# A change to a kernel

A Trainium2 kernel in raw Bass for eight cores. Each change is traced through the code before it is run; then its result is given, and at the end why.

## The inputs

From the reference program:

~~~python
kernel_name = 'mk_macaron_d1_jaxref_1024_b3c9ea'
~~~

The reference program's inputs, by name, type and shape, before any split over the cores:

~~~text
L0_attn_x: float32 [8, 2048, 1024]
L0_attn_w_qkv: float32 [3072, 1024]
L0_attn_b_qkv: float32 [3072]
L0_attn_w_out: float32 [1024, 1024]
L0_attn_b_out: float32 [1024]
L0_ffn_wqkv: float32 [2, 1024, 1536]
L0_ffn_q_scale: float32 [2, 64]
L0_ffn_k_scale: float32 [2, 64]
L0_ffn_wo: float32 [2, 512, 1024]
L0_ffn_ln_g: float32 [2, 1024]
L0_ffn_ln_b: float32 [2, 1024]
L0_ffn_w1: float32 [2, 1024, 5460]
L0_ffn_b1: float32 [2, 5460]
L0_ffn_w2: float32 [2, 2730, 1024]
L0_ffn_b2: float32 [2, 1024]
~~~

## The kernel

This version passes the check below. Parts that the changes do not touch are left out, as marked.

~~~python
import numpy as np
import ml_dtypes
from contextlib import ExitStack
import concourse.bass as bass
import concourse.mybir as mybir
from concourse.bass_utils import run_bass_kernel_spmd
F32 = mybir.dt.float32
BF16 = mybir.dt.bfloat16
AF = mybir.ActivationFunctionType
ALU = mybir.AluOpType
AX = mybir.AxisListType
BF = ml_dtypes.bfloat16
T = 2048
D = 1024
NT = 16
NF = 8
FH = 8
FDH = 64
WIN = 512
HID = 2730
NH = 22
QK_SCALE = 8.0
LH = 16
QN = 4
ST_LN0 = 0
ST_RES = 5
ST_LIN = 6
ST_LN2 = 7
ST_FIN = 12
def st_attn(cl):
    return (1 if cl < 2 else 4) + 2 * cl
def st_mlp(cl):
    return st_attn(cl) + 1
# ... lines 34 to 53 left out
def mask_t_ffn():
    out = np.zeros((128, 5 * 128), np.float32)
    u = np.arange(128)[:, None]
    rr = np.arange(128)[None, :]
    for c, age in enumerate((4, 2, 0, 3, 1)):
        qk = 128 * age + rr - u
        out[:, c * 128:(c + 1) * 128] = ((qk >= 0) & (qk <= WIN)).astype(np.float32)
    return out.astype(BF)
def mask_t_lin():
    k = np.arange(128)[:, None]
    q = np.arange(128)[None, :]
    return (k <= q).astype(np.float32).astype(BF)
def wj_of(j):
    return min(128, HID - 128 * j)
LSTEPS = 4 * NF
LWB = 3
LCH = ([("qk", 16 + i) for i in range(4)] + [("qk", 0), ("qk", 8)] + [("qk", 20 + i) for i in range(4)] + [("qk", 1), ("qk", 9)])
for _p in range(NF):
    LCH += [("o", _p)] + ([("qk", _p + 2), ("qk", _p + 10)] if _p < 6 else [])
def lin_pt_order():
    uses = [("w", 0), ("w", 1), ("ln", 0), ("w", 2), ("w", 3), ("ln", 1), ("ln", 2), ("ln", 3)]
# ... lines 75 to 86 left out
def lin_chunks(st):
    lo = 12 + 3 * min(st, 6) + (1 if st == 7 else 0)
    return list(range(lo, lo + (3 if st < 6 else 1))) if st < NF else []
PT_ORD = lin_pt_order()
W1B = 4
UNITS = [(j, 0) for j in range(3)] + [(j, 1) for j in range(3)] + [(j, th) for j in range(3, NH) for th in range(2)]
NU = len(UNITS)
LN_TILE = {1: (2, 0), 2: (2, 2), 4: (3, 0), 5: (3, 2)}
def unit_end(nw):
    return nw // NH * NU + UNITS.index((nw % NH, 1)) + 1
def ktiles(t):
    return list(range(max(t % 2, t - 4), t + 1, 2)) + list(range(max(1 - t % 2, t - 3), t, 2))
def keven(t):
    return min(3, t // 2 + 1)
def s_count(i):
    cl, r = i // (NT * FH), i % (NT * FH)
    return 2 * (i + 1) - cl * FH - min(r + 1, FH)
class Region:
    def __init__(self, nc, base, tag):
        self.nc, self.off, self.tag = nc, base, tag
    def put(self, name, shape, dtype):
        size = int(np.prod(shape[1:])) * np.dtype(mybir.dt.np(dtype)).itemsize
        t = self.nc.alloc_sbuf_tensor_at(f"{self.tag}_{name}", list(shape), dtype, offset=self.off)
        self.off += (size + 31) & ~31
        return t
SEMS = """const cpp cmask b1z
xio0 xio1 xio2 lnsq lnred lnvar lnln lnrs lnout spill yout
wqkv wo qsr cst0 cst1 cst2 cst3 mkt a_xc a_cast a_xT a_xs a_q a_k a_v a_sq a_ssq a_ln a_rn a_c2 a_add a_mul a_qkT a_qk qsw0 qsw1 ksw0 ksw1 a_vc
a_S a_mx a_ex a_pT a_at a_av a_avc a_rc a_nrm a_oT a_of a_wo res
m_st m_sh0 m_sh1 m_sh2 m_sh3 m_var m_ln m_rs nrmA nrmB nT ln2d ln2a bnd w1_0 w1_1 w1_2 w1_3 w2 mm1 gelu h2 mm2 m_res b2in b2hi b2lo b2out
abr aor l_vb l_init l_wst0 l_wst1 l_wst2 l_ptw l_pt l_a l_ae l_qk l_at l_atm l_ds l_S l_Sb0 l_Sb l_av l_nr l_rc l_otm
l_vp l_v l_out l_res l_var l_ln l_rs l_nrm
vch x1in fin""".split()
class MK:
    def __init__(self):
        self.es = ExitStack()
        self.nc = bass.Bass("TRN2", target_bir_lowering=False)
        self.declare()
        self.place()
        nc = self.nc
        with nc.Block() as blk:
            blk.sync(self.sp)
            blk.tensor(self.pe)
            blk.vector(self.dve)
            blk.scalar(self.act)
            blk.gpsimd(self.pool)
    def din(self, name, shape, dtype):
        return self.nc.dram_tensor(name, list(shape), dtype, kind="ExternalInput").ap()
    def declare(self):
# ... lines 136 to 156 left out
        self.y = nc.dram_tensor("y", [T, D], F32, kind="ExternalOutput").ap()
        self.x2_spill = nc.dram_tensor("x2spill", [T, D], F32, kind="Internal").ap()
        self.b2hl = nc.dram_tensor("b2hl", [2, 2, D], BF16, kind="Internal").ap()
        self.sems = {n: self.es.enter_context(nc.semaphore("s_" + n)) for n in SEMS}
    def place(self):
# ... lines 162 to 179 left out
        a = Region(nc, work, "a")
        self.wqkv = a.put("wqkv", [128, NF, 1536], BF16)
        self.wo = a.put("wo", [128, 4, 1024], BF16)
        self.cs = a.put("cs", [128, 4, NT * 64], BF16)
        m = Region(nc, work, "m")
        self.w1b = m.put("w1b", [128, W1B, NF, 256], BF16)
        self.nrm = m.put("nrm", [128, 4, D], BF16)
        if m.off != work + 24576:
            raise ValueError("w1b and nrm lie under wqkv")
        self.ln2 = m.put("ln2", [128, NF, 1025], BF16)
        a.off = m.off
        self.qsb = a.put("qsb", [128, 2, 2, 64], BF16)
        m.off = a.off
        n = Region(nc, m.off, "n")
        self.xio = n.put("xio", [128, 3, D], F32)
        self.b2f = n.put("b2f", [2, D], F32)
        self.b2h = n.put("b2h", [2, 2, D], BF16)
        self.cq = a.put("cq", [128, 2, 2, NT * 64], BF16)
        self.kf = a.put("kf", [128, 4, 2, T // 2], BF16)
        self.v1 = a.put("v1", [128, NT, FH * 65], BF16)
        self.xs = a.put("xs", [128, 2, NF, 129], BF16)
        self.cast = a.put("cast", [128, 2, D], BF16)
        self.qf = a.put("qf", [128, 2, 512], BF16)
        self.qfs = a.put("qfs", [128, 2, 512], BF16)
        self.kst = a.put("kst", [128, 512], BF16)
        self.ex = a.put("ex", [128, 2, 640], BF16)
        self.at = a.put("at", [128, 2, 640], BF16)
        self.mx = a.put("mx", [128, 8], F32)
        self.c1 = a.put("c1", [128, 1024], F32)
        self.c2 = a.put("c2", [128, 1024], F32)
        self.qs = a.put("qs", [128, 1024], F32)
        self.qpb = a.put("qpb", [128, 1024], BF16)
        self.rn = a.put("rn", [128, 2, 3, 16], F32)
        self.avs = a.put("avs", [128, 2, FH, 65], F32)
        self.rcb = a.put("rcb", [128, 2, FH], F32)
        self.otm = a.put("otm", [128, 512], BF16)
        self.ofm = a.put("ofm", [128, 512], BF16)
        self.Q = m.put("Q", [128, 4, NT, 2], F32)
        self.bst = m.put("bst", [128, 2, 12], F32)
        self.mu = m.put("mu", [128, 4, 8], F32)
        self.rs = m.put("rs", [128, 4, 8], F32)
        self.dif = m.put("dif", [128, 4, 8], F32)
        self.bnd = m.put("bnd", [128, NF, 1], BF16)
# ... lines 223 to 251 left out
        self.PS = es.enter_context(nc.psum_tensor("PS", [128, 4096], F32))
        self.bank = bank = [self.PS[:, 512 * i:512 * (i + 1)] for i in range(8)]
        self.tb = [b.bitcast(BF16) for b in bank]
        self.PT = self.tb[7]
        self.sreg = [self.PS[:, 0:1024], self.PS[:, 1024:2048]]
        self.avr = [b[:, 320:385] for b in bank[4:6]]
        self.qkp = self.PS[:, 3072:4096]
        self.pa, self.pg = bank[0:3], bank[3:6]
        self.pt2 = [self.tb[7], self.tb[6]]
        self.lqkb = bank[0:2]
        self.lat2 = bank[2:4]
# ... lines 263 to 266 left out
    def stage_end(self, k):
        return {ST_LN0 + 1: ("lnout", NT), 2: ("res", 32), 3: ("m_res", 32), 4: ("res", 64), ST_RES: ("m_res", 64),
                ST_LIN: ("fin", NT), ST_LN2: ("l_res", 2 * NT), ST_LN2 + 1: ("lnout", 2 * NT), 9: ("res", 96),
                10: ("m_res", 96), 11: ("res", 128), ST_FIN: ("m_res", 128)}[k]
    def wait_stage(self, e, k):
        name, count = self.stage_end(k)
        e.wait_ge(self.sems[name], count)
    def xt(self, t):
        return self.X[:, t * D:(t + 1) * D]
    def sp(self, e):
# ... lines 277 to 281 left out
        e.dma_start(out=self.b2f[:], in_=self.fb2).then_inc(s["b2in"], 16)
        for t in range(NT):
            if t == 4:
                e.wait_ge(s["b2hi"], 1)
                e.wait_ge(s["b2lo"], 1)
                for k in range(2):
                    e.dma_start(out=self.b2hl[:, k, :], in_=self.b2h[:, k, :]).then_inc(s["b2out"], 16)
            if t >= 3:
                e.wait_ge(s["lnout"], t - 2)
            e.dma_start(out=self.xio[:, t % 3, :], in_=self.x_in[t * 128:(t + 1) * 128, :]).then_inc(s[f"xio{t % 3}"], 16)
        self.sp_tabs(e, 0)
        for cl in range(4):
            if cl == 2:
                self.sp_reload(e, 0, self.x_in)
                self.wait_stage(e, ST_LN2)
                for t in range(NT):
                    e.dma_start(out=self.x2_spill[t * 128:(t + 1) * 128, :], in_=self.xt(t)).then_inc(s["spill"], 16)
                self.sp_tabs(e, cl)
            for t in range(NT):
                self.sp_swap(e, cl, t)
            self.sp_mlp(e, cl)
            if cl % 2 == 0:
                self.sp_tabs(e, cl + 1)
        e.wait_ge(s["spill"], 16 * NT)
        self.sp_reload(e, 1, self.x2_spill)
        for t in range(NT):
            e.wait_ge(s["fin"], NT + t + 1)
            e.dma_start(out=self.y[t * 128:(t + 1) * 128, :], in_=self.xt(t)).then_inc(s["yout"], 16)
        e.wait_ge(s["yout"], 16 * NT)
    def sp_tabs(self, e, cl):
        s = self.sems
        self.wait_aw(e, cl)
        for i in range(4):
            e.dma_start(out=self.cs[:, i, :], in_=self.c_tabs[i]).then_inc(s[f"cst{i}"], 16)
    def wait_aw(self, e, cl):
        if cl == 2:
            self.wait_stage(e, ST_LN2)
        elif cl:
            e.wait_ge(self.sems["mm1"], cl * 2 * NU)
    def sp_swap(self, e, cl, t):
        s = self.sems
        e.wait_ge(s["a_qk"], cl * NT + t + 1)
        for a, b in ((0, 64), (64, 0)):
            if t % 2:
                e.dma_start(out=self.kf[a:a + 64, :, 1, t // 2 * 128:(t // 2 + 1) * 128],
                            in_=self.kst[b:b + 64, :].rearrange("p (c u) -> p c u", u=128)).then_inc(s[f"ksw{t // 2 % 2}"], 16)
            e.dma_start(out=self.qfs[a:a + 64, t % 2, :], in_=self.qf[b:b + 64, t % 2, :]).then_inc(s[f"qsw{t % 2}"], 16)
    def sp_mlp(self, e, cl):
        s, Q = self.sems, self.Q
        for b in range(4):
            t0, t1 = 4 * b, 4 * b + 4
            e.wait_ge(s["m_st"], cl * (NT + 1) + 1 + min(t1 + 1, NT))
            e.dma_start(out=Q[0:127, 1, t0:t1, :], in_=Q[1:128, 0, t0:t1, :]).then_inc(s[f"m_sh{b}"], 16)
            up = min(t1, NT - 1)
            e.dma_start(out=Q[127:128, 1, t0:up, :], in_=Q[0:1, 0, t0 + 1:up + 1, :]).then_inc(s[f"m_sh{b}"], 16)
            e.dma_start(out=Q[1:128, 2, t0:t1, :], in_=Q[0:127, 3, t0:t1, :]).then_inc(s[f"m_sh{b}"], 16)
            dn = max(t0, 1)
            e.dma_start(out=Q[0:1, 2, dn:t1, :], in_=Q[127:128, 3, dn - 1:t1 - 1, :]).then_inc(s[f"m_sh{b}"], 16)
    def sp_reload(self, e, n, src):
        s = self.sems
        self.wait_stage(e, ST_FIN if n else ST_RES)
        for t in range(NT):
            if t >= 3:
                e.wait_ge(s["fin"], n * NT + t - 2)
            e.dma_start(out=self.xio[:, t % 3, :], in_=src[t * 128:(t + 1) * 128, :]).then_inc(s[f"xio{t % 3}"], 16)
    def xio_count(self, n, t):
        per = len(range(t % 3, NT, 3))
        return 16 * (n * per + t // 3 + 1)
# ... lines 350 to 363 left out
        for cl in range(4):
# ... lines 365 to 369 left out
    def pool_aw(self, e, cl):
        s, l = self.sems, cl % 2
        self.wait_aw(e, cl)
        for f in range(NF):
            e.dma_start(out=self.wqkv[:, f, :], in_=self.fw_qkv[l, f * 128:(f + 1) * 128, :]).then_inc(s["wqkv"], 16)
        for c in range(4):
            e.dma_start(out=self.wo[:, c, :], in_=self.fwo[l, c * 128:(c + 1) * 128, :]).then_inc(s["wo"], 16)
        for k, w in ((0, self.fqs), (1, self.fks)):
            row = w[l].unsqueeze(0)
            for dst, src in ((self.qsb[:, 0, k, :], row), (self.qsb[:, 1, k, 0:32], row[:, 32:64]), (self.qsb[:, 1, k, 32:64], row[:, 0:32])):
                e.dma_start(out=dst, in_=src.broadcast_to([128, dst.shape[1]])).then_inc(s["qsr"], 16)
    def pool_attn(self, e, cl):
        s = self.sems
        self.wait_stage(e, st_attn(cl))
        g0 = cl * NT
        e.memset(self.xs[:, 0, :, 0:1], 0.0).then_inc(s["a_xc"], 1)
        self.pool_cast(e, cl, 0)
        self.pool_cast(e, cl, 1)
        self.pool_xcol(e, cl, 0)
        self.pool_xcol(e, cl, 1)
        self.pool_add(e, g0)
        self.pool_mul(e, g0)
        for t in range(NT):
            g = g0 + t
            if t:
                self.pool_norm(e, g - 1)
            if t < NT - 1:
                self.pool_add(e, g + 1)
                self.pool_mul(e, g + 1)
            else:
                e.wait_ge(s["a_v"], g + 1)
                self.pool_w1(e, cl, 0, W1B)
            if t < NT - 2:
                self.pool_cast(e, cl, t + 2)
                self.pool_xcol(e, cl, t + 2)
        self.pool_norm(e, g0 + NT - 1)
    def pool_cast(self, e, cl, t):
        s, g = self.sems, cl * NT + t
        if g >= 2:
            e.wait_ge(s["a_xT"], g - 1)
        e.tensor_copy(self.cast[:, t % 2, :], self.xt(t)).then_inc(s["a_cast"], 1)
    def pool_xcol(self, e, cl, t):
        s, g = self.sems, cl * NT + t
        if t < NT - 1:
            e.wait_ge(s["a_xs"], g + 1)
            e.tensor_copy(self.xs[:, 1 - t % 2, :, 0:1], self.xs[:, t % 2, :, 128:129]).then_inc(s["a_xc"], 1)
    def pool_add(self, e, g):
        s = self.sems
        if g:
            e.wait_ge(s["a_mul"], g)
        for k in range(2):
            e.wait_ge(s["a_c2"], 2 * g + k + 1)
            e.tensor_add(self.qs[:, k * 512:(k + 1) * 512], self.c1[:, k * 512:(k + 1) * 512],
                         self.c2[:, k * 512:(k + 1) * 512]).then_inc(s["a_add"], 1)
    def pool_mul(self, e, g):
        s = self.sems
        e.wait_ge(s["a_rn"], g + 1)
        e.wait_ge(s["a_add"], 2 * g + 2)
        if g:
            e.wait_ge(s["a_qkT"], g)
        e.tensor_tensor(self.qpb[:].rearrange("p (h u) -> p h u", u=64), self.qs[:].rearrange("p (h u) -> p h u", u=64),
                        self.rn[:, g % 2, 2, :].unsqueeze(2).broadcast_to([128, 16, 64]), ALU.mult).then_inc(s["a_mul"], 1)
    def pool_norm(self, e, g):
        s = self.sems
        e.wait_ge(s["a_rc"], g + 1)
        e.wait_ge(s["a_avc"], FH * (g + 1))
        if g:
            e.wait_ge(s["a_oT"], g)
        e.tensor_tensor(self.otm[:].rearrange("p (h u) -> p h u", u=64), self.avs[:, g % 2, :, 0:64],
                        self.rcb[:, g % 2, :].unsqueeze(2).broadcast_to([128, FH, 64]), ALU.mult).then_inc(s["a_nrm"], 1)
# ... lines 440 to 456 left out
    def pool_w1(self, e, cl, nw, upto):
        s, l = self.sems, cl % 2
        w1v = self.fw1[l].rearrange("(a p) (two h) -> p a two h", p=128, two=2)
        while nw < upto:
            j, slot = nw % NH, nw % W1B
            wj = wj_of(j)
            if nw >= W1B:
                e.wait_ge(s["mm1"], cl * 2 * NU + unit_end(nw - W1B))
            dst = self.w1b[:, slot, :, 0:256 if wj == 128 else 128].rearrange("p a (two h) -> p a two h", two=2)
            for k in range(2):
                e.dma_start(out=dst[:, :, k, 0:wj], in_=w1v[:, :, k, 128 * j:128 * j + wj]).then_inc(s[f"w1_{slot}"], 16)
            nw += 1
        return nw
    def pool_nrm(self, e, cl, b):
        s = self.sems
        n = cl * 4 + b
        e.wait_ge(s["m_rs"], n + 1)
        if b:
            e.wait_ge(s["nT"], 4 * n)
        for i4 in range(4):
            t = 4 * b + i4
            i = e.tensor_scalar(self.nrm[:, i4, 512:1024], self.X[:, t * D + 512:(t + 1) * D],
                                self.mu[:, b, 4 + i4:5 + i4], self.rs[:, b, 4 + i4:5 + i4], ALU.subtract, ALU.mult)
        i.then_inc(s["nrmB"], 1)
    def pool_lin(self, e):
# ... lines 482 to 493 left out
        for st in range(LSTEPS):
            q, p = st // NF, st % NF
            nw = self.pool_w(e, nw, min(len(LCH), 12 + LWB + 3 * st))
            if q < 3 and 2 <= p < 6:
                self.pool_lnorm(e, (q + 1) * QN + p - 2)
# ... lines 499 to 505 left out
    def pool_w(self, e, nw, upto):
        s = self.sems
        while nw < upto:
            kind, i = LCH[nw]
            src = self.aw_out[i * 128:(i + 1) * 128, :] if kind == "o" else self.aw_qkv[i * 128:(i + 1) * 128, :]
            if nw >= LWB:
                e.wait_ge(s["l_ptw"], PT_ORD["w", nw - LWB] + 1)
            e.dma_start(out=self.wst[:, nw % LWB, :], in_=src).then_inc(s[f"l_wst{nw % LWB}"], 16)
            nw += 1
        return nw
    def pool_lnorm(self, e, n):
        s = self.sems
        if n >= 2:
            e.wait_ge(s["l_ptw"], PT_ORD["ln", n - 2] + 1)
        e.wait_ge(s["l_rs"], n + 1)
        lst = self.lst[:, n % 4, :]
        e.tensor_scalar(self.lncast[:, n % 2, :], self.xt(n), lst[:, 12:13], lst[:, 15:16],
                        ALU.subtract, ALU.mult).then_inc(s["l_nrm"], 1)
    def pe(self, e):
        s = self.sems
        e.wait_ge(s["cmask"], 64)
        e.wait_ge(s["const"], 1)
        for cl in range(4):
            if cl == 2:
                self.pe_lin(e)
            self.pe_attn(e, cl)
            self.pe_mlp(e, cl)
    def pe_attn(self, e, cl):
        s = self.sems
        self.wait_stage(e, st_attn(cl))
        g0, last = cl * NT, (cl + 1) * NT * FH - 1
        self.pe_xT(e, cl, 0, self.tb[7])
        e.wait_ge(s["wqkv"], 128 * (cl + 1))
        self.pe_qkv(e, cl, 0, 0, self.bank[6], 0, NF)
        self.pe_qkv(e, cl, 0, 1, self.bank[7], 0, NF)
        self.pe_qkv(e, cl, 0, 2, self.bank[2], 0, NF)
        self.pe_xT(e, cl, 1, self.tb[3])
        self.pe_qkT(e, g0)
        self.pe_s(e, cl, g0 * FH)
        e.wait_ge(s["wo"], 64 * (cl + 1))
        for t in range(NT):
            g = g0 + t
            for h in range(FH):
                i = g * FH + h
                if i < last:
                    self.pe_s(e, cl, i + 1)
                self.pe_fill(e, cl, t, h, 0)
                if i > g0 * FH:
                    self.pe_av(e, cl, i - 1)
                self.pe_fill(e, cl, t, h, 1)
                self.pe_pT(e, cl, i)
        self.pe_av(e, cl, last)
        self.pe_oT(e, g0 + NT - 1)
        for oh in range(2):
            self.pe_wo(e, g0 + NT - 1, oh, self.bank[6 - oh])
    def pe_fill(self, e, cl, t, h, part):
        s, g, n = self.sems, cl * NT + t, t + 1
        lo, hi = (0, 4) if part == 0 else (4, 8)
        at = (h, part)
        if n < NT:
# ... lines 566 to 571 left out
            elif at == (2, 1):
                e.wait_ge(s["a_c2"], 2 * g + 3)
                self.pe_qkv(e, cl, n, 2, self.bank[6], 0, 4)
            elif at == (3, 0):
# ... lines 576 to 578 left out
            elif at == (6, 1) and n + 1 < NT:
                e.wait_ge(s["a_qk"], g + 2)
                self.pe_xT(e, cl, n + 1, self.tb[7])
        if t:
            if at == (3, 1):
                if n < NT:
                    e.wait_ge(s["a_c2"], 2 * g + 4)
                self.pe_oT(e, g - 1)
            elif at == (4, 1):
                if n < NT:
                    e.wait_ge(s["a_vc"], g + 2)
                self.pe_wo(e, g - 1, 0, self.bank[6])
            elif at == (6, 0):
                e.wait_ge(s["res"], 2 * g - 1)
                self.pe_wo(e, g - 1, 1, self.bank[6])
    def pe_xT(self, e, cl, t, reg):
        s, g = self.sems, cl * NT + t
        e.wait_ge(s["a_cast"], g + 1)
        for fc in range(NF):
            i = e.transpose(reg[:, fc * 128:(fc + 1) * 128], self.cast[:, t % 2, fc * 128:(fc + 1) * 128], self.ident[:])
        i.then_inc(s["a_xT"], 1)
    def pe_qkv(self, e, cl, t, k, reg, lo, hi):
        s, g = self.sems, cl * NT + t
        if lo == 0:
            e.wait_ge(s["a_xs"], g + 1)
            e.wait_ge(s["a_xc"], g + 1)
        for fc in range(lo, hi):
            off = 1 if fc < 4 else 0
            i = e.matmul(reg, self.xs[:, t % 2, fc, off:off + 128], self.wqkv[:, fc, k * 512:(k + 1) * 512],
                         start=(fc == 0), stop=(fc == NF - 1))
        if hi == NF:
            i.then_inc(s[("a_q", "a_k", "a_v")[k]], 1)
    def pe_qkT(self, e, g):
        s = self.sems
        e.wait_ge(s["a_c2"], 2 * g + 2)
        e.wait_ge(s["a_mul"], g + 1)
        if g % NT >= 2:
            e.wait_ge(s["a_of"], g - 1)
        for c in range(8):
            i = e.transpose(self.tb[7][:, c * 128:(c + 1) * 128], self.qpb[:, c * 128:(c + 1) * 128], self.ident[:])
        i.then_inc(s["a_qkT"], 1)
    def s_reg(self, i):
        t = i // FH % NT
        ne = keven(t)
        return self.sreg[i % 2][:, 512 - ne * 128:512 + (len(ktiles(t)) - ne) * 128]
    def pe_s(self, e, cl, i):
        s = self.sems
        g, h = i // FH, i % FH
        t, hc = g % NT, h // 2
        m, ne = len(ktiles(t)), keven(t)
        if h == 0:
            e.wait_ge(s["a_qk"], g + 1)
            e.wait_ge(s[f"qsw{t % 2}"], 32 * (cl * NT // 2 + t // 2 + 1))
            if t % 2:
                e.wait_ge(s[f"ksw{t // 2 % 2}"], 32 * (cl * NT // 4 + t // 4 + 1))
        if i >= 2:
            e.wait_ge(s["a_ex"], i - 1)
        reg = self.s_reg(i)
        for k, n, col in ((0, ne, 0), (1, m - ne, ne)):
            if n:
                par = (t + k) % 2
                half = (h + par) % 2
                q = (self.qfs if par else self.qf)[64 * half:64 * half + 64, t % 2, hc * 128:(hc + 1) * 128]
                hi = (t - k) // 2 + 1
                kv = self.kf[64 * half:64 * half + 64, hc, par, (hi - n) * 128:hi * 128]
                e.matmul(reg[:, col * 128:(col + n) * 128], q, kv, start=True, stop=True).then_inc(s["a_S"], 1)
    def pe_pT(self, e, cl, i):
        s = self.sems
        m = len(ktiles(i // FH % NT))
        e.wait_ge(s["a_ex"], i + 1)
        if i >= 2:
            e.wait_ge(s["a_avc"], i - 1)
        for c in range(m):
            x = e.transpose(self.tb[4 + i % 2][:, c * 128:(c + 1) * 128], self.ex[:, i % 2, c * 128:(c + 1) * 128], self.ident[:])
        x.then_inc(s["a_pT"], 1)
    def pe_av(self, e, cl, i):
        s = self.sems
        g, h = i // FH, i % FH
        kts = ktiles(g % NT)
        e.wait_ge(s["a_at"], i + 1)
        if h == 0:
            e.wait_ge(s["a_vc"], g + 1)
        for c, kt in enumerate(kts):
            x = e.matmul(self.avr[i % 2], self.at[:, i % 2, c * 128:(c + 1) * 128], self.v1[:, kt, h * 65:(h + 1) * 65],
                         start=(c == 0), stop=(c == len(kts) - 1))
        x.then_inc(s["a_av"], 1)
    def pe_oT(self, e, g):
        s = self.sems
        e.wait_ge(s["a_nrm"], g + 1)
        for c in range(4):
            i = e.transpose(self.tb[7][:, c * 128:(c + 1) * 128], self.otm[:, c * 128:(c + 1) * 128], self.ident[:])
        i.then_inc(s["a_oT"], 1)
    def pe_wo(self, e, g, oh, reg):
        s = self.sems
        e.wait_ge(s["a_of"], g + 1)
        for c in range(4):
            i = e.matmul(reg, self.ofm[:, c * 128:(c + 1) * 128], self.wo[:, c, oh * 512:(oh + 1) * 512],
                         start=(c == 0), stop=(c == 3))
        i.then_inc(s["a_wo"], 1)
    def pe_mlp(self, e, cl):
# ... lines 679 to 681 left out
        for g in range(2):
            cg = cl * 2 + g
            for u, (j, th) in enumerate(UNITS):
# ... lines 685 to 700 left out
                if wj == 128:
                    self.pe_w1(e, self.pa[r % 3], w[:, :, 0:128], th)
                    self.pe_w1(e, self.pg[r % 3], w[:, :, 128:256], th).then_inc(s["mm1"], 1)
                else:
                    self.pe_w1(e, self.pa[r % 3][0:64 + wj, :], w[:, :, 0:64 + wj], th).then_inc(s["mm1"], 1)
                if g == 0 and u < 3:
                    self.pe_lnpair(e, cl, 1, u)
            for tt in range(8):
                r = g * (NU + 8) + NU + tt
                if tt < 3:
                    e.wait_ge(s["h2"], cg * NU + NU - 2 + tt)
                else:
                    e.wait_ge(s["m_res"], 2 * (cg * 8 + tt - 2))
                if tt == 0:
                    e.wait_ge(s["w2"], 16 * (NH + 1) * (cl + 1))
                for j in range(NH):
                    kj = 128 if j < NH - 1 else wj_of(j) + 2
                    if tt == 0 and j == NH - 1:
                        e.wait_ge(s["h2"], (cg + 1) * NU)
# ... lines 720 to 727 left out
    def pe_w1(self, e, reg, w, th):
        for fc in range(NF):
            off = (1 if fc < 4 else 0) + th * 512
            i = e.matmul(reg, w[:, fc, :], self.ln2[:, fc, off:off + 512], start=(fc == 0), stop=(fc == NF - 1))
        return i
    def w1_loads(self, cl, nw):
        return cl * len(range(nw % W1B, 2 * NH, W1B)) + nw // W1B + 1
    def wait_ln2(self, e, cl, b):
        s = self.sems
        n = 2 * (cl * 4 + b + 1)
        e.wait_ge(s["ln2d"], n)
        e.wait_ge(s["ln2a"], n)
# ... lines 740 to 831 left out
    def pe_w(self, e, c):
        s = self.sems
        e.wait_ge(s[f"l_wst{c % LWB}"], 16 * (c // LWB + 1))
        e.wait_ge(s["l_pt"], PT_ORD["w", c])
        for fc in range(NF):
            i = e.transpose(self.PT[:, fc * 128:(fc + 1) * 128], self.wst[:, c % LWB, fc * 128:(fc + 1) * 128], self.ident[:])
        i.then_inc(s["l_ptw"], 1)
    def pe_lnT(self, e, n):
        s = self.sems
        e.wait_ge(s["l_nrm"], n + 1)
        e.wait_ge(s["l_pt"], PT_ORD["ln", n])
        for fc in range(NF):
            i = e.transpose(self.PT[:, fc * 128:(fc + 1) * 128], self.lncast[:, n % 2, fc * 128:(fc + 1) * 128], self.ident[:])
        i.then_inc(s["l_ptw"], 1)
    def pe_loT(self, e, st):
        s = self.sems
        e.wait_ge(s["l_otm"], st + 1)
        e.wait_ge(s["l_pt"], PT_ORD["o", st])
        for i4 in range(QN):
            i = e.transpose(self.PT[:, i4 * 128:(i4 + 1) * 128], self.lotm[:, i4, :], self.ident[:])
        i.then_inc(s["l_ptw"], 1)
# ... lines 853 to 865 left out
    def pe_v(self, e, n):
        s = self.sems
        q, hf, i4 = n // 8, n // 4 % 2, n % 4
        if n < 8:
            e.wait_ge(s["l_pt"], PT_ORD["w", LCH.index(("qk", 16 + 4 * hf + 3))] + 1)
        e.wait_ge(s["l_pt"], PT_ORD["ln", q * QN + i4] + 1)
        if n:
            e.wait_ge(s["l_v"], n)
        for fc in range(NF):
            i = e.matmul(self.lvb, self.ln1[:, q % 2, fc, i4 * 128:(i4 + 1) * 128],
                         self.wt[:, fc, 2048 + hf * 512:2048 + (hf + 1) * 512], start=(fc == 0), stop=(fc == NF - 1))
        i.then_inc(s["l_vp"], 1)
    def pe_out(self, e, n, reg):
        s = self.sems
        q, i4, oh = n // 8, n // 2 % 4, n % 2
        e.wait_ge(s["l_pt"], PT_ORD["o", q * NF + NF - 1] + 1)
        if n:
            e.wait_ge(s["l_res"], n - (n > LSTEPS - NF))
        for fc in range(NF):
            e.matmul(reg, self.lofm[:, q % 2, fc, i4 * 128:(i4 + 1) * 128], self.woT[:, fc, oh * 512:(oh + 1) * 512],
                     start=(fc == 0), stop=False)
        e.matmul(reg, self.onesb[:], self.aorow[0:1, oh * 512:(oh + 1) * 512], start=False, stop=True).then_inc(s["l_out"], 1)
# ... lines 888 to 905 left out
        for cl in range(4):
# ... lines 907 to 915 left out
    def chain(self, e, ins):
        self.nch += 1
        ins.then_inc(self.sems["vch"], 1)
        e.wait_ge(self.sems["vch"], self.nch)
    def ln_cols(self, n):
        t = n % 16
        return [self.stat[:, t * 4 + i:t * 4 + i + 1] for i in range(4)]
# ... lines 923 to 935 left out
    def dve_fin(self, e, n):
        s = self.sems
        for t in range(NT):
            e.wait_ge(s[f"xio{t % 3}"], self.xio_count(n + 1, t))
            i = e.scalar_tensor_tensor(self.xt(t), self.xt(t), 0.5, self.xio[:, t % 3, :], ALU.mult, ALU.add)
            i.then_inc(s["fin"], 1)
    def dve_attn(self, e, cl):
        s = self.sems
        self.wait_stage(e, st_attn(cl))
        g0, last = cl * NT, (cl + 1) * NT * FH - 1
        for t in range(NT):
            e.memset(self.v1[:, t, :].rearrange("p (h u) -> p h u", u=65)[:, :, 64:65], 1.0)
        e.wait_ge(s["qsr"], 96 * (cl + 1))
        for i4 in range(4):
            e.wait_ge(s[f"cst{i4}"], 16 * (cl + 1))
# ... lines 951 to 953 left out
            i = e.tensor_tensor(ov, tv, qv, ALU.mult)
        i.then_inc(s["mkt"], 1)
        e.wait_ge(s["mkt"], cl + 1)
        self.dve_rot(e, cl, 0, 0)
        self.dve_rot(e, cl, 0, 1)
# ... lines 959 to 982 left out
    def dve_rot(self, e, cl, t, k):
        s, g = self.sems, cl * NT + t
        qk = self.bank[6 + k].rearrange("p (h u) -> p h u", u=64)
        c1 = self.c1[:, k * 512:(k + 1) * 512].rearrange("p (h u) -> p h u", u=64)
        c2 = self.c2[:, k * 512:(k + 1) * 512].rearrange("p (h u) -> p h u", u=64)
        e.wait_ge(s["a_sq"], 2 * g + k + 1)
        if g:
            e.wait_ge(s["a_add"], 2 * g - 1 + k)
        for which, dst, src, lo, hi in ((0, c1, qk, 0, 64), (1, c2[:, :, 0:32], qk[:, :, 32:64], 0, 32), (1, c2[:, :, 32:64], qk[:, :, 0:32], 32, 64)):
            tab = self.cq[:, which, k, t * 64 + lo:t * 64 + hi].unsqueeze(1).broadcast_to([128, FH, hi - lo])
            i = e.tensor_tensor(dst, src, tab, ALU.mult)
        i.then_inc(s["a_c2"], 1)
    def dve_ssq(self, e, g):
        s = self.sems
        e.wait_ge(s["a_sq"], 2 * g + 2)
        if g >= 2:
            e.wait_ge(s["a_ln"], g - 1)
        e.reduce_sum(self.rn[:, g % 2, 0, :].unsqueeze(2), self.scr[:].rearrange("p (h u) -> p h u", u=64),
                     axis=AX.X).then_inc(s["a_ssq"], 1)
    def dve_max(self, e, cl, i):
        s = self.sems
        e.wait_ge(s["a_S"], s_count(i))
        if i >= 4:
            e.wait_ge(s["a_ex"], i - 3)
        e.reduce_max(self.mx[:, i % 4:i % 4 + 1], self.s_reg(i), axis=AX.X, negate=True).then_inc(s["a_mx"], 1)
    def dve_at(self, e, i):
        s = self.sems
        t = i // FH % NT
        m, lo = len(ktiles(t)), 3 - keven(t)
        e.wait_ge(s["a_pT"], i + 1)
        if i >= 2:
            e.wait_ge(s["a_av"], i - 1)
        e.tensor_tensor(self.at[:, i % 2, 0:m * 128], self.tb[4 + i % 2][:, 0:m * 128], self.maskf[:, lo * 128:(lo + m) * 128],
                        ALU.mult).then_inc(s["a_at"], 1)
    def dve_rc(self, e, g):
        s = self.sems
        e.wait_ge(s["a_avc"], FH * (g + 1))
        if g >= 2:
            e.wait_ge(s["a_nrm"], g - 1)
        e.reciprocal(self.rcb[:, g % 2, :].unsqueeze(2), self.avs[:, g % 2, :, 64:65]).then_inc(s["a_rc"], 1)
    def dve_res(self, e, g, oh, reg):
        s, t = self.sems, g % NT
        e.wait_ge(s["a_wo"], 2 * g + oh + 1)
        xo = self.X[:, t * D + oh * 512:t * D + (oh + 1) * 512]
        e.tensor_tensor(xo, reg, xo, ALU.add).then_inc(s["res"], 1)
# ... lines 1028 to 1077 left out
    def dve_stat(self, e, cl, t):
        s = self.sems
        st = self.bst[:, t % 2, :]
        if t >= 2:
            e.wait_ge(s["m_st"], cl * (NT + 1) + t)
        e.bn_stats(st[:, 0:6], self.X[:, t * D:t * D + 512])
        self.chain(e, e.bn_stats(st[:, 6:12], self.X[:, t * D + 512:(t + 1) * D]))
        e.bn_aggr(self.Q[:, 0, t, :], st[:, 0:6])
        e.bn_aggr(self.Q[:, 3, t, :], st[:, 6:12]).then_inc(s["m_st"], 1)
    def dve_block(self, e, cl, b):
        s = self.sems
        t0 = 4 * b
        e.wait_ge(s[f"m_sh{b}"], 64 * (cl + 1))
        e.wait_ge(s["m_st"], cl * (NT + 1) + 1 + min(t0 + 5, NT))
        A, B = self.Q[:, 0:2, t0:t0 + 4, :], self.Q[:, 2:4, t0:t0 + 4, :]
        two = lambda a: a.rearrange("p (v i) -> p v i", i=4)
# ... lines 1094 to 1101 left out
    def dve_nrm(self, e, cl, b):
        s = self.sems
        n = cl * 4 + b
        e.wait_ge(s["m_rs"], n + 1)
        if b:
            e.wait_ge(s["nT"], 4 * n)
        for i4 in range(4):
            t = 4 * b + i4
            i = e.tensor_scalar(self.nrm[:, i4, 0:512], self.X[:, t * D:t * D + 512],
                                self.mu[:, b, i4:i4 + 1], self.rs[:, b, i4:i4 + 1], ALU.subtract, ALU.mult)
        i.then_inc(s["nrmA"], 1)
    def dve_lnpair(self, e, cl, b, k):
        s, l = self.sems, cl % 2
        e.wait_ge(s["nT"], (cl * 4 + b) * 4 + k + 1)
        for f2 in range(2):
            fc = 2 * k + f2
            i = e.tensor_scalar(self.ln2[:, fc, 1 + b % 2 * 512:513 + b % 2 * 512], self.pt2[k % 2][:, f2 * 512:(f2 + 1) * 512],
                                self.lg_pp[:, l * 8 + fc:l * 8 + fc + 1], self.lb_pp[:, l * 8 + fc:l * 8 + fc + 1], ALU.mult, ALU.add)
        i.then_inc(s["ln2d"], 1)
# ... lines 1121 to 1187 left out
    def dve_lstat(self, e, n):
        s = self.sems
        lst = self.lst[:, n % 4, :]
        if n >= 4:
            e.wait_ge(s["l_nrm"], n - 3)
        e.bn_stats(lst[:, 0:6], self.xt(n)[:, 0:512])
        self.chain(e, e.bn_stats(lst[:, 6:12], self.xt(n)[:, 512:1024]))
        e.bn_aggr(lst[:, 12:14], lst[:, 0:12]).then_inc(s["l_var"], 1)
    def dve_lnT(self, e, n):
        s = self.sems
        e.wait_ge(s["l_ptw"], PT_ORD["ln", n] + 1)
        e.tensor_copy(self.ln1[:, n // QN % 2, :, n % QN * 128:(n % QN + 1) * 128],
                      self.PT[:].rearrange("p (cc u) -> p cc u", u=128)).then_inc(s["l_pt"], 1)
    def dve_w(self, e, c):
        s = self.sems
        e.wait_ge(s["l_ptw"], PT_ORD["w", c] + 1)
        e.tensor_copy(self.w_dst(c), self.PT[:].rearrange("p (cc u) -> p cc u", u=128)).then_inc(s["l_pt"], 1)
    def w_dst(self, c):
        kind, i = LCH[c]
        return (self.woT if kind == "o" else self.wt)[:, :, i * 128:(i + 1) * 128]
    def dve_v(self, e, n):
        s = self.sems
        hf, i4 = n // 4 % 2, n % 4
        e.wait_ge(s["l_vp"], n + 1)
        e.tensor_tensor(self.v1l[:, i4, hf * 520:(hf + 1) * 520].rearrange("p (h u) -> p h u", u=65)[:, :, 0:64],
                        self.lvb.rearrange("p (h u) -> p h u", u=64),
                        self.vb[:, hf * 512:(hf + 1) * 512].rearrange("p (h u) -> p h u", u=64), ALU.add).then_inc(s["l_v"], 1)
    def dve_qk(self, e, st, qi):
        s = self.sems
        dst = (self.lqf, self.lkf)[qi]
        e.wait_ge(s["l_ae"], 2 * st + qi + 1)
        e.scalar_tensor_tensor(dst[:, st % 2, :], self.lr[:, qi, :], 1.0, self.le[:, qi, :], ALU.add, ALU.min).then_inc(s["l_qk"], 1)
    def dve_lres(self, e, n, reg):
        s = self.sems
        t, oh = n // 2, n % 2
        e.wait_ge(s["l_out"], n + 1)
        xo = self.X[:, t * D + oh * 512:t * D + (oh + 1) * 512]
        e.tensor_tensor(xo, reg, xo, ALU.add).then_inc(s["l_res"], 1)
    def act(self, e):
        s = self.sems
        e.wait_ge(s["const"], 1)
        for t in range(NT):
            self.act_ln(e, t, self.xio[:, t % 3, :], (f"xio{t % 3}", self.xio_count(0, t)))
        for cl in range(4):
            if cl == 2:
                self.act_lin(e)
                for t in range(NT):
                    self.act_ln(e, NT + t, self.xt(t), self.stage_end(ST_LN2))
            self.act_attn(e, cl)
            self.act_mlp(e, cl)
    def act_ln(self, e, n, src, ready):
        s = self.sems
        sc, qc, nm, rs = self.ln_cols(n)
        e.wait_ge(s[ready[0]], ready[1])
        if n:
            e.wait_ge(s["lnred"], n)
        e.activation(self.scr[:], src, AF.Square).then_inc(s["lnsq"], 1)
        e.wait_ge(s["lnvar"], n + 1)
        e.activation(sc, qc, AF.Ln, bias=self.eps5).then_inc(s["lnln"], 1)
        e.wait_ge(s["lnln"], n + 1)
        e.activation(rs, sc, AF.Exp, scale=self.nhalf).then_inc(s["lnrs"], 1)
    def act_attn(self, e, cl):
        s = self.sems
        self.wait_stage(e, st_attn(cl))
        g0, last = cl * NT, (cl + 1) * NT * FH - 1
        self.act_xs(e, cl, 0, self.tb[7])
        self.act_sq(e, g0, 0)
        self.act_sq(e, g0, 1)
        self.act_v(e, g0, self.bank[2])
        self.act_xs(e, cl, 1, self.tb[3])
        self.act_rn(e, g0)
        self.act_qk(e, g0)
        self.act_exp(e, g0 * FH)
        for t in range(NT):
            g = g0 + t
            for h in range(FH):
                i = g * FH + h
                if i < last:
                    self.act_exp(e, i + 1)
                if i > g0 * FH:
                    self.act_av(e, i - 1)
                if h < 2 and t < NT - 1:
# ... lines 1270 to 1277 left out
                if h == 6 and t < NT - 2:
                    self.act_xs(e, cl, t + 2, self.tb[7])
        self.act_av(e, last)
        self.act_of(e, g0 + NT - 1)
    def act_xs(self, e, cl, t, reg):
        s, g = self.sems, cl * NT + t
        e.wait_ge(s["a_xT"], g + 1)
        e.copy(self.xs[:, t % 2, :, 1:129], reg.rearrange("p (c u) -> p c u", u=128)).then_inc(s["a_xs"], 1)
    def act_sq(self, e, g, k):
        s = self.sems
        e.wait_ge(s[("a_q", "a_k")[k]], g + 1)
        if g:
            e.wait_ge(s["a_ssq"], g)
        e.activation(self.scr[:, k * 512:(k + 1) * 512], self.bank[6 + k], AF.Square).then_inc(s["a_sq"], 1)
    def act_rn(self, e, g):
        s = self.sems
        r = self.rn[:, g % 2, :, :]
        e.wait_ge(s["a_ssq"], g + 1)
        e.activation(r[:, 1, :], r[:, 0, :], AF.Ln, bias=self.tiny).then_inc(s["a_ln"], 1)
        e.wait_ge(s["a_ln"], g + 1)
        if g >= 2:
            e.wait_ge(s["a_mul"], g - 1)
        e.activation(r[:, 2, :], r[:, 1, :], AF.Exp, scale=self.nhalf).then_inc(s["a_rn"], 1)
    def act_v(self, e, g, reg):
        s = self.sems
        e.wait_ge(s["a_v"], g + 1)
        e.copy(self.v1[:, g % NT, :].rearrange("p (h u) -> p h u", u=65)[:, :, 0:64],
               reg.rearrange("p (h u) -> p h u", u=64)).then_inc(s["a_vc"], 1)
    def act_qk(self, e, g):
        s, t = self.sems, g % NT
        e.wait_ge(s["a_qkT"], g + 1)
        e.copy(self.qf[:, t % 2, :], self.tb[7][:, 0:512])
        k = self.kst[:].rearrange("p (c u) -> p c u", u=128) if t % 2 else self.kf[:, :, 0, t // 2 * 128:(t // 2 + 1) * 128]
        e.copy(k, self.tb[7][:, 512:1024].rearrange("p (c u) -> p c u", u=128)).then_inc(s["a_qk"], 1)
    def act_exp(self, e, i):
        s = self.sems
        m = len(ktiles(i // FH % NT))
        e.wait_ge(s["a_mx"], i + 1)
        if i >= 2:
            e.wait_ge(s["a_pT"], i - 1)
        e.activation(self.ex[:, i % 2, 0:m * 128], self.s_reg(i), AF.Exp,
                     bias=self.mx[:, i % 4:i % 4 + 1]).then_inc(s["a_ex"], 1)
    def act_av(self, e, i):
        s = self.sems
        g, h = i // FH, i % FH
        e.wait_ge(s["a_av"], i + 1)
        if h == 0 and g >= 2:
            e.wait_ge(s["a_nrm"], g - 1)
        e.copy(self.avs[:, g % 2, h, :], self.avr[i % 2]).then_inc(s["a_avc"], 1)
    def act_of(self, e, g):
        s = self.sems
        e.wait_ge(s["a_oT"], g + 1)
        if g:
            e.wait_ge(s["a_wo"], 2 * g)
        e.copy(self.ofm[:], self.tb[7][:, 0:512]).then_inc(s["a_of"], 1)
    def act_mlp(self, e, cl):
        s, l = self.sems, cl % 2
# ... lines 1335 to 1339 left out
        for g in range(2):
            cg = cl * 2 + g
            for u, (j, th) in enumerate(UNITS):
# ... lines 1343 to 1348 left out
                if wj == 128:
                    src, bias = self.pg[r % 3], self.b1g_pp[:, l * NH + j:l * NH + j + 1]
                else:
                    src, bias = self.pa[r % 3][64:64 + wj, :], self.b1g_pp[64:64 + wj, l * NH + j:l * NH + j + 1]
                e.activation(self.gbf[0:wj, u % 3, :], src, AF.Gelu, bias=bias).then_inc(s["gelu"], 1)
# ... lines 1354 to 1358 left out
    def act_rs(self, e, cl, b):
        s = self.sems
        n = cl * 4 + b + 1
        e.wait_ge(s["m_var"], n)
        e.activation(self.dif[:, b, :], self.rs[:, b, :], AF.Ln, bias=self.eps5).then_inc(s["m_ln"], 1)
        e.wait_ge(s["m_ln"], n)
        e.activation(self.rs[:, b, :], self.dif[:, b, :], AF.Exp, scale=self.nhalf).then_inc(s["m_rs"], 1)
    def act_lnpair(self, e, cl, b, k):
        s, l = self.sems, cl % 2
        e.wait_ge(s["nT"], (cl * 4 + b) * 4 + k + 1)
        for f2 in range(2):
            fc = 2 * k + f2
            i = e.activation(self.ln2[:, fc, 1 + b % 2 * 512:513 + b % 2 * 512], self.pt2[k % 2][:, f2 * 512:(f2 + 1) * 512],
                             AF.Identity, bias=self.lb_pp[:, l * 8 + fc:l * 8 + fc + 1], scale=self.lg_pp[:, l * 8 + fc:l * 8 + fc + 1])
        i.then_inc(s["ln2a"], 1)
    def act_lin(self, e):
# ... lines 1375 to 1388 left out
        for st in range(LSTEPS):
            q, p = st // NF, st % NF
            e.wait_ge(s["l_ptw"], PT_ORD["k", st] + 1)
            e.copy(self.ktm[:].rearrange("p i u -> p (i u)"), self.PT[:, 0:512]).then_inc(s["l_pt"], 1)
            if q < 3 and 2 <= p < 6:
                self.act_lrs(e, (q + 1) * QN + p - 2)
# ... lines 1395 to 1406 left out
    def act_lrs(self, e, n):
        s = self.sems
        lst = self.lst[:, n % 4, :]
        e.wait_ge(s["l_var"], n + 1)
        e.activation(lst[:, 14:15], lst[:, 13:14], AF.Ln, bias=self.eps5).then_inc(s["l_ln"], 1)
        e.wait_ge(s["l_ln"], n + 1)
        e.activation(lst[:, 15:16], lst[:, 14:15], AF.Exp, scale=self.nhalf).then_inc(s["l_rs"], 1)
    def act_w(self, e, c):
        s = self.sems
        e.wait_ge(s["l_ptw"], PT_ORD["w", c] + 1)
        e.copy(self.w_dst(c), self.PT[:].rearrange("p (cc u) -> p cc u", u=128)).then_inc(s["l_pt"], 1)
    def act_oT(self, e, st):
        s = self.sems
        e.wait_ge(s["l_ptw"], PT_ORD["o", st] + 1)
        e.copy(self.lofm[:, st // NF % 2, st % NF, :], self.PT[:, 0:512]).then_inc(s["l_pt"], 1)
    def act_lqk(self, e, st, qi):
        s = self.sems
        bias = self.bqk[:, qi * NF + st % NF:qi * NF + st % NF + 1]
        e.wait_ge(s["l_a"], 2 * st + qi + 1)
        if st:
            e.wait_ge(s["l_qk"], 2 * st - 1 + qi)
        e.activation(self.le[:, qi, :], self.lqkb[qi], AF.Exp, bias=bias)
        e.activation(self.lr[:, qi, :], self.lqkb[qi], AF.Relu, bias=bias).then_inc(s["l_ae"], 1)
_CACHE = {}
def _get_mk():
    if "mk" not in _CACHE:
        _CACHE["mk"] = MK()
    return _CACHE["mk"]
# ... lines 1435 to 1469 left out
~~~

## The check

Each version is built for the chip and then run in the instruction-level simulator with its race detector on. The run must end, and the outputs must be finite and agree with the reference within bounds. A version can fail by a data race, a semaphore race, a deadlock, NaN or inf, wrong values, a read of memory that it has not written, or a refusal by the build. The simulator fills memory that was never written with NaN and refuses most reads of bytes that still belong to an earlier tile.

## Change 1, to the kernel above

~~~diff
--- before.py
+++ after.py
@@ -111,7 +111,7 @@
         return t
 SEMS = """const cpp cmask b1z
 xio0 xio1 xio2 lnsq lnred lnvar lnln lnrs lnout spill yout
-wqkv wo qsr cst0 cst1 cst2 cst3 mkt a_xc a_cast a_xT a_xs a_q a_k a_v a_sq a_ssq a_ln a_rn a_c2 a_add a_mul a_qkT a_qk qsw0 qsw1 ksw0 ksw1 a_vc
+wqkv wo qsr cst0 cst1 cst2 cst3 mkt a_xc a_cast a_xT a_xs a_q a_k a_v a_sq a_ssq a_ln a_rn a_c2 a_add a_mul a_qkT a_qf a_qk a_qsw a_vc
 a_S a_mx a_ex a_pT a_at a_av a_avc a_rc a_nrm a_oT a_of a_wo res
 m_st m_sh0 m_sh1 m_sh2 m_sh3 m_var m_ln m_rs nrmA nrmB nT ln2d ln2a bnd w1_0 w1_1 w1_2 w1_3 w2 mm1 gelu h2 mm2 m_res b2in b2hi b2lo b2out
 abr aor l_vb l_init l_wst0 l_wst1 l_wst2 l_ptw l_pt l_a l_ae l_qk l_at l_atm l_ds l_S l_Sb0 l_Sb l_av l_nr l_rc l_otm
@@ -201,7 +201,6 @@
         self.cast = a.put("cast", [128, 2, D], BF16)
         self.qf = a.put("qf", [128, 2, 512], BF16)
         self.qfs = a.put("qfs", [128, 2, 512], BF16)
-        self.kst = a.put("kst", [128, 512], BF16)
         self.ex = a.put("ex", [128, 2, 640], BF16)
         self.at = a.put("at", [128, 2, 640], BF16)
         self.mx = a.put("mx", [128, 8], F32)
@@ -297,8 +296,6 @@
                 for t in range(NT):
                     e.dma_start(out=self.x2_spill[t * 128:(t + 1) * 128, :], in_=self.xt(t)).then_inc(s["spill"], 16)
                 self.sp_tabs(e, cl)
-            for t in range(NT):
-                self.sp_swap(e, cl, t)
             self.sp_mlp(e, cl)
             if cl % 2 == 0:
                 self.sp_tabs(e, cl + 1)
@@ -318,14 +315,6 @@
             self.wait_stage(e, ST_LN2)
         elif cl:
             e.wait_ge(self.sems["mm1"], cl * 2 * NU)
-    def sp_swap(self, e, cl, t):
-        s = self.sems
-        e.wait_ge(s["a_qk"], cl * NT + t + 1)
-        for a, b in ((0, 64), (64, 0)):
-            if t % 2:
-                e.dma_start(out=self.kf[a:a + 64, :, 1, t // 2 * 128:(t // 2 + 1) * 128],
-                            in_=self.kst[b:b + 64, :].rearrange("p (c u) -> p c u", u=128)).then_inc(s[f"ksw{t // 2 % 2}"], 16)
-            e.dma_start(out=self.qfs[a:a + 64, t % 2, :], in_=self.qf[b:b + 64, t % 2, :]).then_inc(s[f"qsw{t % 2}"], 16)
     def sp_mlp(self, e, cl):
         s, Q = self.sems, self.Q
         for b in range(4):
@@ -389,6 +378,7 @@
         self.pool_xcol(e, cl, 1)
         self.pool_add(e, g0)
         self.pool_mul(e, g0)
+        self.pool_qsw(e, g0)
         for t in range(NT):
             g = g0 + t
             if t:
@@ -401,6 +391,9 @@
                 self.pool_w1(e, cl, 0, W1B)
             if t < NT - 2:
                 self.pool_cast(e, cl, t + 2)
+            if t < NT - 1:
+                self.pool_qsw(e, g + 1)
+            if t < NT - 2:
                 self.pool_xcol(e, cl, t + 2)
         self.pool_norm(e, g0 + NT - 1)
     def pool_cast(self, e, cl, t):
@@ -413,6 +406,15 @@
         if t < NT - 1:
             e.wait_ge(s["a_xs"], g + 1)
             e.tensor_copy(self.xs[:, 1 - t % 2, :, 0:1], self.xs[:, t % 2, :, 128:129]).then_inc(s["a_xc"], 1)
+    def pool_qsw(self, e, g):
+        s, k = self.sems, g % 2
+        e.wait_ge(s["a_mul"], g + 1)
+        e.wait_ge(s["a_cast"], min(g + 2, g // NT * NT + NT) if g % NT else g + 2)
+        e.wait_ge(s["a_qf"], g + 1)
+        e.tensor_copy(self.qfs[0:64, k, :], self.qf[64:128, k, :]).then_inc(s["a_qsw"], 1)
+        e.wait_ge(s["a_qsw"], 2 * g + 1)
+        e.tensor_copy(self.qfs[64:128, k, :], self.qf[0:64, k, :]).then_inc(s["a_qsw"], 1)
+        e.wait_ge(s["a_qsw"], 2 * g + 2)
     def pool_add(self, e, g):
         s = self.sems
         if g:
@@ -628,9 +630,7 @@
         m, ne = len(ktiles(t)), keven(t)
         if h == 0:
             e.wait_ge(s["a_qk"], g + 1)
-            e.wait_ge(s[f"qsw{t % 2}"], 32 * (cl * NT // 2 + t // 2 + 1))
-            if t % 2:
-                e.wait_ge(s[f"ksw{t // 2 % 2}"], 32 * (cl * NT // 4 + t // 4 + 1))
+            e.wait_ge(s["a_qsw"], 2 * g + 2)
         if i >= 2:
             e.wait_ge(s["a_ex"], i - 1)
         reg = self.s_reg(i)
@@ -1306,9 +1306,14 @@
     def act_qk(self, e, g):
         s, t = self.sems, g % NT
         e.wait_ge(s["a_qkT"], g + 1)
-        e.copy(self.qf[:, t % 2, :], self.tb[7][:, 0:512])
-        k = self.kst[:].rearrange("p (c u) -> p c u", u=128) if t % 2 else self.kf[:, :, 0, t // 2 * 128:(t // 2 + 1) * 128]
-        e.copy(k, self.tb[7][:, 512:1024].rearrange("p (c u) -> p c u", u=128)).then_inc(s["a_qk"], 1)
+        e.copy(self.qf[:, t % 2, :], self.tb[7][:, 0:512]).then_inc(s["a_qf"], 1)
+        kf = self.kf[:, :, t % 2, t // 2 * 128:(t // 2 + 1) * 128]
+        kT = self.tb[7][:, 512:1024].rearrange("p (c u) -> p c u", u=128)
+        if t % 2:
+            e.copy(kf[0:64], kT[64:128])
+            e.copy(kf[64:128], kT[0:64]).then_inc(s["a_qk"], 1)
+        else:
+            e.copy(kf, kT).then_inc(s["a_qk"], 1)
     def act_exp(self, e, i):
         s = self.sems
         m = len(ktiles(i // FH % NT))
~~~

### Trace

1. Hunks in order.
- SEMS: `qsw0 qsw1 ksw0 ksw1` go; `a_qf` and `a_qsw` come.
- `place`: `kst` (512 bf16, 1024 bytes per partition) goes, so `ex`, `at`, `mx` and later buffers of region `a` move down.
- `sp` and `sp_swap`: the swap DMAs from `qf` to `qfs` and `kst` to `kf` go, with SP's wait on `a_qk`.
- `pool_attn`: `pool_qsw` after the first `pool_mul`, then per trip between cast and xcol.
- `pool_qsw`: two Pool copies of 64 partitions, waiting on `a_mul`, `a_cast`, `a_qf`, `a_qsw`.
- `pe_s`: waits `a_qsw >= 2g+2`.
- `act_qk`: `qf` copy increments `a_qf`; odd tiles write `kf` in two partition-shifted copies from bank 7.

2. Are the swapped values unchanged? Formerly `kf[0:64, :, 1, ...]` got `kst[64:128]`, and the reverse. Now `e.copy(kf[0:64], kT[64:128])` and its mirror do so: t=1 writes par 1, columns 0:128; t=15 writes columns 896:1024. Shapes are [64,4,128] on both sides. `qfs[0:64, k]` gets `qf[64:128, k]`; k = g%2 equals t%2 because NT=16 is even. The two layouts match the reader, which uses `qfs` when `par` is 1.

3. Are the operands legal? The ACT copies read PSUM at partition 64 and write SBUF at 0, in bf16; the mirror goes the other way. Partition steps are one row in dim 0. The kernel already reads `self.pa[r % 3][64:64 + wj, :]` into `gbf[0:wj]` on ACT. The Pool copies have SBUF on both sides, so the no-PSUM rule is met. The GPSIMD page of the Trainium skill describes Pool instructions that read partitions another core wrote, and demands a semaphore wait for them. It does not state a ban on different input and output starts. This remains a residual build risk, without evidence of refusal.

4. Pool ordering inside `pool_qsw`. Program order does not bind the eight cores. The source `qf` is written by ACT, and `a_qf >= g+1` covers that. The first copy writes `qfs[0:64]` and the second `qfs[64:128]`: disjoint, and separated by `a_qsw >= 2g+1`. The final wait at 2g+2 holds later Pool work until both are done.

5. Can the self-waits be met? At g=g0: casts 0 and 1 have been issued, so `a_cast` reaches g0+2, and g%NT=0 asks g0+2. Trip t=0: cast 2 precedes `qsw(g0+1)`, which asks min(g0+3, g0+16)=g0+3, the count then. Middle t=7: `qsw(g0+8)` asks g0+10; casts 0..9 give g0+10. Trip t=14: no cast; `qsw(g0+15)` asks min(g0+17, g0+16)=g0+16, already reached at t=13. `a_mul` asks g+1 and `pool_mul` of that tile precedes each. For cl=3, g=63 asks `a_cast` 64, the total. All are met.

6. Does Pool blocking on `a_qf` close a cycle? Prologue: Pool passes xcol 0 and 1, add, mul, then awaits `a_qf` g0+1. ACT runs `act_xs` 1 before `act_rn` and `act_qk`; PE runs `pe_qkT` before `pe_s`, which awaits `a_qsw`. `pe_qkT` needs `a_mul`, which came before the qsw. The first trip is free.
Trip t: `qsw(g+1)` needs ACT's `act_qk(g+1)`, thus PE's qkT(g+1). The exact fill and ACT slots are left out, but PE at (6,1) waits `a_qk >= g+2`, so qkT comes no later. Then `pe_xT(n+1)` needs `a_cast` g+3, and `pool_cast(t+2)` stands before the qsw. `pool_xcol(t+2)` stands after it and needs `a_xs` g+3, which ACT makes at h=6. PE's oT at (3,1) needs norm(g-1), issued at the top of the same Pool trip. At h=7 PE blocks in `pe_s` for `a_qsw` 2g+4, with Pool needing only the earlier qkT and ACT copy. QKV for n at tile t needs `a_xc` g+2, from xcol(t) in Pool trip t-2, behind qsw(t-1), already passed. At t=15 there is no further qsw. Order is forward throughout.

7. Reuse of `qf` and `qfs`. ACT overwriting slot g%2 at g+2 awaits qkT(g+2). PE issued that after every S matmul of tile g; the TensorE page says matmuls complete in program order. PE also had waited `a_qsw` 2g+2, so both Pool reads of `qf` for g are done. Pool overwriting `qfs` waits `a_qf` of g+2, which inherits the same chain.

8. Bank 7 and `kf` visibility. The first odd `kf` copy carries no increment; the second does. The PSUM page gives ScalarE as strict FIFO, and the semaphore is attached to the last of three engine instructions reading bank 7. PE writes bank 7 next only after `e.wait_ge(s["a_qk"], g + 2)`. `pe_s` also waits `a_qk >= g+1` before reading `kf`. Even tiles make one copy as formerly.

9. What did SP's removed wait guard? SP reaches `sp_mlp` earlier but there waits `m_st`; its Q writes overlay the first bytes of `cq`, whose printed reader is `dve_rot`. `m_st` comes from DVE itself, after DVE's own writes into Q. `sp_tabs` for the next cl waits `mm1`, and `sp_reload` waits stage ends. Nothing printed relied on the swap wait.

10. Moved writers of `kf` par 1 at cl=0. From `m.off`: xio 0..12288, b2f to 16384, b2h to 20480; `cq` 0..8192, `kf` 8192..24576. So `b2h` with k=1 lies under `kf` c=2, par 1, now written by ACT instead of SP. Is the `b2out` read finished? ACT wrote c=2, par 0, over k=0, before as well, and both reads share `b2out`, so a safe wait has to be 32. The consumer of `b2out` is in left-out lines (pool, pool_mlp), so this cannot be settled and is not counted as a fault.

11. Shift by 1024 bytes. `kst` followed cq, kf, v1, xs, cast, qf, qfs; only `ex` onward moves, and alignment of 32 holds. The printed early prefetch is `pool_w1` into `w1b`, the first 16384 bytes under `wqkv`, unmoved. Some other m buffers are in left-out lines; printed attention stages end on `res`, after the moved buffers' last use. Space only shrinks.

12. Semaphore race? `a_qf` and `a_qk` have ACT only as incrementer, `a_qsw` Pool only. Totals per cl are 16, 16 and 32, consistent with g counting on over cl. No clear exists.

13. Weighing: no printed fault emerged. The riskiest access is Pool's cross-partition write of `qfs`, closed by `e.wait_ge(s["a_qsw"], 2 * g + 2)` in both `pool_qsw` and `pe_s`. The residual doubts are the operand rule for shifted Pool copies and the unseen `b2out` wait. The forecast is that the version passes.

Verdict before the run: it passes the check (chance of passing: 82 in 100).

### Result

The version passed the check.

## Why change 1 passed

A near version failed with a data race:

~~~text
RaceCondition: Serialization hazard (Pool instruction with Q7 core 4 reading SBUF partitions 64-79 then Pool instruction with Q7 core 0 reading SBUF partitions 64-79): the earlier instruction is Pool instruction #48 and engine Pool is only synchronized with Pool instructions through #47 when the current instruction issues; two Q7 cores both reading, or both writing, the same 16 SBUF partitions at the same time can corrupt data and hang the Pool engine (seen on trn2 hardware). Make the Pool engine wait for the earlier instruction's completion before it issues the current one.
Earlier instruction:
[cut]
~~~

From that version to this one:

~~~diff
--- before.py
+++ after.py
@@ -409,7 +409,11 @@
     def pool_qsw(self, e, g):
         s, k = self.sems, g % 2
+        e.wait_ge(s["a_mul"], g + 1)
+        e.wait_ge(s["a_cast"], min(g + 2, g // NT * NT + NT) if g % NT else g + 2)
         e.wait_ge(s["a_qf"], g + 1)
-        e.tensor_copy(self.qfs[0:64, k, :], self.qf[64:128, k, :])
+        e.tensor_copy(self.qfs[0:64, k, :], self.qf[64:128, k, :]).then_inc(s["a_qsw"], 1)
+        e.wait_ge(s["a_qsw"], 2 * g + 1)
         e.tensor_copy(self.qfs[64:128, k, :], self.qf[0:64, k, :]).then_inc(s["a_qsw"], 1)
+        e.wait_ge(s["a_qsw"], 2 * g + 2)
     def pool_add(self, e, g):
         s = self.sems
@@ -627,5 +631,5 @@
         if h == 0:
             e.wait_ge(s["a_qk"], g + 1)
-            e.wait_ge(s["a_qsw"], g + 1)
+            e.wait_ge(s["a_qsw"], 2 * g + 2)
         if i >= 2:
             e.wait_ge(s["a_ex"], i - 1)
~~~

The riskiest spot is `pool_qsw` among full-width Pool work. In a Pool compute instruction the cores are counted from the operand's start partition. `self.qf[64:128, k, :]` starts at partition 64, so core 0 reads partitions 64-79. In a full-width copy starting at partition 0, core 4 reads them. The message states the rule: two Q7 cores both reading, or both writing, the same 16 partitions need a wait between the instructions.

In the near version the first swap copy waited only for `a_qf`. That wait already covers `pool_mul` of the same tile, because ACT waits `a_qkT` and PE's `pe_qkT` waits `a_mul`. It does not cover `self.pool_cast(e, cl, t + 2)`, issued just before the swap in trips t=0 to 13. That cast is therefore the likely instruction #48; the message does not print its name.

The version that passed adds `e.wait_ge(s["a_cast"], min(g + 2, g // NT * NT + NT) if g % NT else g + 2)`. In trip 0, tile g0+1 asks g0+3, which is cast 2. The leaving side has the same exposure: core 0 writes `qfs[64:80]` in the second copy, which full-width work gives to core 4. `e.wait_ge(s["a_qsw"], 2 * g + 2)` holds later Pool work. Dropping that line alone was not run. The simulator pass does not settle behaviour on a chip.

The trace in hindsight. The forecast was right. Steps 4 and 5 carried it, but only partly: step 5 showed that the `a_cast` and `a_mul` waits can be met and never asked what they prevent. Step 4's final wait is the right guard for work after the swap.

Step 8 is false in "PE writes bank 7 next only after `e.wait_ge(s["a_qk"], g + 2)`". That wait stands under `n + 1 < NT`, so it is absent at t=14, where n + 1 is 16. There, and after the prologue's `pe_qkT`, the `a_qk` wait in `pe_s` orders the next write. Step 6 makes the same slip with "PE at (6,1) waits `a_qk >= g+2`": at t=14 that wait is absent, and the bound on qkT is the `a_qk` wait of `pe_s` at h=7.

Step 13 is incomplete: `a_qsw` does not order the preceding cast; `a_cast` does. The pass settles for this run the doubts over shifted Pool operands and `b2out`. Steps 6, 10 and 11 leaned on left-out lines.

To carry over. When a Pool copy starting at partition 64 is placed among full-width Pool instructions, check for a completion wait on the Pool instruction before it and on the copy before the next one, even where the buffers differ.
